# A change to a kernel

A Trainium2 kernel in raw Bass. Each change is traced through the code before it is run; then its result is given, and at the end why.

## The kernel

This version passes the check below. Parts that the changes do not touch are left out, as marked.

~~~python
import concourse.bass as bass
from concourse import mybir
from contextlib import ExitStack
from itertools import islice
def gnn_program(nc, x, src, dst, etype, W_emb, b_emb, bases, w_coe, self_loop, bn_gamma, bn_beta,
                bn_mean, bn_var, comp, basis, root, bias1, gat_w, att_src, att_dst, gat_bias, out):
    f32, bf16, i32, u8 = mybir.dt.float32, mybir.dt.bfloat16, mybir.dt.int32, mybir.dt.uint8
    ALU, ACT, AX = mybir.AluOpType, mybir.ActivationFunctionType, mybir.AxisListType
    P = 128
    N, D = x.shape
    E = src.shape[0]
    R = comp.shape[0]
# ... lines 13 to 24 left out
    GRP = [[(t, min(4, T - t)) for t in range(0, T, 4)]] * 4
    NG = [len(g) for g in GRP]
    FIRST = [sum(NG[:l]) for l in range(5)]
# ... lines 28 to 30 left out
    SUB = 3
    NSUB = NT // SUB
    assert NSUB * SUB == NT
    SW = SUB * D
    REST = N - NT * P
    RING = 4
    XRING = 3
    DENSE_STEPS = range(-2, NSUB + 5)
    OFF_B0 = 0
    OFF_B1 = OFF_B0 + D
    OFF_B2 = OFF_B1 + D
    BRW = OFF_B2 + D
    ctx = ExitStack()
    with ctx:
        def sb(name, shape, dt=f32):
            return ctx.enter_context(nc.sbuf_tensor(name, shape, dt))
        def sem(name):
            return ctx.enter_context(nc.semaphore(name))
# ... lines 49 to 61 left out
        sm_d = dram("sm_d", (N, 1), i32)
# ... lines 63 to 70 left out
        G = sb("G", [P, T * D])
        g3 = G[:, :].rearrange("p (t f) -> p t f", f=D)
# ... lines 73 to 77 left out
        XT, XDT, SUM, HT, (HM, ST) = ([EW[:, (2 * i + k) * 512:(2 * i + k + 1) * 512] for k in range(2)] for i in range(5))
        XS = (HM, ST)
        OT = [CBM[:, k * 512:(k + 1) * 512] for k in range(4)]
        XB = [sb(f"XB{k}", [P, SW]) for k in range(XRING)]
        Z = [sb(f"Z{k}", [P, SW]) for k in range(RING)]
# ... lines 83 to 90 stand in the diff
        V = [sb("V0", [P, B * D]), sb("V1", [P, B * D]), sb("V2", [P, R * D])]
# ... lines 92 to 97 stand in the diff
        TYP = [sb(f"TYP{k}", [P, 512], u8) for k in range(2)]
        KC = sb("KC", [P, D + 1])
# ... lines 100 to 102 left out
        src_i = sb("src_i", [P, T], i32)
        lead_i = sb("lead_i", [P, T], i32)
        slot_i = sb("slot_i", [P, T], i32)
# ... lines 106 to 122 left out
        (Wemb, rt, gbb, attb, wcb, slf, sc, vt, wT, wbc, BR, BRV, Cm, IM, tmp, FBC, fld, bs, bn4) = places(
            CBM, P, [D, D, D, 2 * D, 2 * R * B, 2 * D, 2 * D, 2 * D, 2 * D, 2 * P, BRW, B * D, P, D, D, 2 * T, 2 * T, 2 * B * D, 8 * D])
# ... lines 125 to 152 left out
            CBM[:, 2 * T * H:], T, [H * P] * 6 + [H * T] * 4 + [T] * 2 + [P] * 2 + [H] * 2 + [2 * H] * 2 + [T])
        EA, ESR = places(xT3, P, [T * H] * 2)
        AS, = places(V[2], P, [T * H])
        DG, CX, PN, PF, CM = (DG0, DG1), (CX0, CX1), (PN0, PN1), (PF0, PF1), (CM0, CM1)
        BK = [ctx.enter_context(nc.psum_tensor(f"BK{k}", [P, 512], f32)) for k in range(8)]
        edge_tiles_set, edges_loaded, weights_loaded = sem("edge_tiles_set"), sem("edges_loaded"), sem("weights_loaded")
        ident_ready, edge_prep, edge_columns, carry_masks = (sem(n) for n in ("ident_ready", "edge_prep", "edge_columns", "carry_masks"))
        indices_ready, index_consts, table_filled = (sem(n) for n in ("indices_ready", "index_consts", "table_filled"))
        flags_ready, flags_stored, flags_loaded = (sem(n) for n in ("flags_ready", "flags_stored", "flags_loaded"))
        places_zeroed, count_ends, counts_carried = (sem(n) for n in ("places_zeroed", "count_ends", "counts_carried"))
        coefs_ready, coefs_stored, coefs1_ready, coefs1_stored = (sem(n) for n in ("coefs_ready", "coefs_stored", "coefs1_ready", "coefs1_stored"))
        parts_ready, bias_parts, bias_parts_stored = sem("parts_ready"), sem("bias_parts"), sem("bias_parts_stored")
        weight_products, act_weights, dve_weights = (sem(n) for n in ("weight_products", "act_weights", "dve_weights"))
        dense_weights, dense_products, bias_ready = (sem(n) for n in ("dense_weights", "dense_products", "bias_ready"))
        blocks_zeroed, bases_loaded, bases_combined, parts_taken, parts_stored, parts_moved, relation_done = (
            sem(n) for n in ("blocks_zeroed", "bases_loaded", "bases_combined", "parts_taken", "parts_stored", "parts_moved", "relation_done"))
        pool_tick, dve_order = sem("pool_tick"), sem("dve_order")
        slots_set, slots_found = sem("slots_set"), sem("slots_found")
        gathered = [sem(f"gathered{k}") for k in range(8)]
        x_loaded = [sem(f"x_loaded{k}") for k in range(XRING)]
        out_stored = [sem(f"out_stored{k}") for k in range(RING)]
        x_transposed, xT_copied, h1_made, hT_ready, h2_made = (sem(n) for n in ("x_transposed", "xT_copied", "h1_made", "hT_ready", "h2_made"))
        p_ready, p_squared, q_made, z_ready, z_squared, out_ready = (sem(n) for n in ("p_ready", "p_squared", "q_made", "z_ready", "z_squared", "out_ready"))
        y_mean2, y_variance, y_deviation, y_scale = (sem(n) for n in ("y_mean2", "y_variance", "y_deviation", "y_scale"))
        z_variance, z_deviation, z_scale = (sem(n) for n in ("z_variance", "z_deviation", "z_scale"))
        src_transposed, srcT_ready, dst_transposed, dstT_ready = (sem(n) for n in ("src_transposed", "srcT_ready", "dst_transposed", "dstT_ready"))
        coefs_loaded = [sem(f"coefs_loaded{k}") for k in range(3)]
        types_loaded = [sem(f"types_loaded{k}") for k in range(2)]
        typed_rows, half_used, scores_taken, scores_summed = (sem(n) for n in ("typed_rows", "half_used", "scores_taken", "scores_summed"))
        coefs_applied, products_made, sums_ready, nodesT_ready = (sem(n) for n in ("coefs_applied", "products_made", "sums_ready", "nodesT_ready"))
        rows_made, rows_taken, back_made, back_taken, masked = (sem(n) for n in ("rows_made", "rows_taken", "back_made", "back_taken", "masked"))
        bias_rows = [sem(f"bias_rows{k}") for k in range(2)]
        nodesT_stored = sem("nodesT_stored")
        nodesT_loaded = [sem(f"nodesT_loaded{k}") for k in range(2)]
        x_kept = [sem(f"x_kept{k}") for k in range(4)]
        x_back = [sem(f"x_back{k}") for k in range(2)]
        table_stored = sem("table_stored")
        y_stored = sem("y_stored")
        stats_ready, deviations_ready, shift_ready, rows_normal = (sem(n) for n in ("stats_ready", "deviations_ready", "shift_ready", "rows_normal"))
        attention_pe, attention_act, attention_dve = (sem(n) for n in ("attention_pe", "attention_act", "attention_dve"))
        node_parts, node_ends, edges_weighted = (sem(n) for n in ("node_parts", "node_ends", "edges_weighted"))
        weighted, weightedT, sums_back, finals_loaded = sem("weighted"), sem("weightedT"), sem("sums_back"), [sem(f"finals_loaded{k}") for k in range(2)]
        final_stats, final_deviations, final_shift, final_rows = (sem(n) for n in ("final_stats", "final_deviations", "final_shift", "final_rows"))
        scattered = [sem(f"scattered{k}") for k in range(4)]
        def schedule():
            ks = iter(DENSE_STEPS)
# ... lines 199 to 209 left out
            rest = list(ks)
# ... lines 211 to 214 left out
        DENSE = {0: lambda s: 3 if s < 12 else 1, "relations": 0, "between": (0, 13, 2), 1: lambda s: 1 + int(s % 3 == 0), 2: lambda s: 0}
        ITEMS = schedule()
        def first_products(s):
            ks = [k for kind, l, i, steps in ITEMS for k in steps if (l, i) <= (2, s) and kind != "scores"]
            return min(ks[-1] + 2, NSUB + 1)
# ... lines 220 to 225 stand in the diff
        def group(l, g):
            t0, w = GRP[l][g]
            return FIRST[l] + g, t0, w, w * P
# ... lines 229 to 234 left out
        BATCHES = ([(kind, g) for g in range(NG[0]) for kind in ("x", "node")]
# ... lines 236 to 238 left out
        for i, (kind, g) in enumerate(BATCHES):
# ... lines 240 to 242 left out
        def landed(eng, kind, g):
            s, _, after = GATHER[kind, g]
            eng.wait_ge(s, after)
        def bc_mid(a, n):
            return a.unsqueeze(1).broadcast_to([a.shape[0], n, a.shape[1]])
        def bc_in(a, n):
            return a.unsqueeze(2).broadcast_to([a.shape[0], a.shape[1], n])
        def cut(a, f):
            return a.rearrange("p (b f) -> p b f", f=f)
# ... lines 252 to 271 left out
        def _(sp):
# ... lines 273 to 287 left out
            def dense(k):
                if (a := sub(k, 1)) and a[0] + XRING <= NSUB:
                    q, _, _ = a
                    sp.wait_ge(x_transposed, q + 1)
                    load_x(q + XRING)
                if (a := sub(k, -4)):
                    q, y, _ = a
                    sp.wait_ge(out_ready, q + 1)
                    if q == NSUB:
                        sp.dma_start(out[NT * P:N, :], Z[y][P - REST:P, 0:D]).then_inc(out_stored[y], 16)
# ... lines 298 to 333 left out
            def load_coefficients(l, g):
                n, t0, w, c = group(l, g)
                buf, done, _ = ring_of(n)
                sp.dma_start(cut(buf[:, 0:B * c], c), bcast(cb_d[l][:, t0 * P:t0 * P + c])).then_inc(done, 16)
            def load_types(g):
# ... lines 339 to 342 left out
                else:
                    sp.wait_ge(products_made, FIRST[2])
                sp.dma_start(TYP[k][:, 0:c], bcast(ty_d[0, t0 * P:t0 * P + c])).then_inc(types_loaded[k], 16)
                sp.dma_start(CI[k][:, 0:c], bcast(ci_d[0, t0 * P:t0 * P + c])).then_inc(types_loaded[k], 16)
            def next_coefficients(l, s):
                for g in ((0, 1) if l == 0 and s == -1 else (s + 2,)):
                    n = FIRST[l] + g
                    if n < FIRST[2] and (s >= 0 or l == 0) and s < NG[l]:
                        if n >= 3:
                            sp.wait_ge(products_made, n - 2)
# ... lines 353 to 355 left out
            def before(l, s):
# ... lines 357 to 366 left out
                if l == 0:
                    if s >= 1:
                        sp.wait_ge(products_made, n - 1)
# ... lines 370 to 372 left out
                    sp.dma_start(xs_d[t0 * P:t0 * P + c, :].rearrange("(t p) f -> p t f", p=P),
                                 g3[:, t0:t0 + w, :]).then_inc(x_kept[(s + 1) % 4], 16)
                if l == 1:
                    sp.wait_ge(products_made, n - 1)
# ... lines 377 to 383 left out
                    if s >= 1:
                        sp.wait_ge(rows_taken, n - 1)
                    sp.dma_start(cut(XS[k][:, 0:c], D), xs_d[t0 * P:t0 * P + c, :].rearrange("(t p) f -> p t f", p=P)
                                 ).then_inc(x_back[k], 16)
            def after(l, s):
                if l == 0 and 0 <= s - 1 < NG[l]:
                    n, t0, w, c = group(l, s - 1)
                    sp.wait_ge(masked, n + 1)
                    sp.dma_start(hT_d[:, t0 * P:t0 * P + c], HM[:, 0:c]).then_inc(nodesT_stored, 16)
                if l != 1 and 0 <= s - 1 < NG[l]:
                    n, t0, w, c = group(l, s - 1)
                    sp.wait_ge(back_taken, n + 1)
                    tab = h_d if l == 0 else l_d
                    sp.dma_start(tab[t0 * P:t0 * P + c, :].rearrange("(t p) f -> p t f", p=P),
                                 cut(ST[:, 0:c], D)).then_inc(table_stored, 16)
                if l == 1 and 0 <= s - 2 < NG[l]:
                    n, t0, w, c = group(l, s - 2)
                    sp.wait_ge(rows_normal, s)
                    sp.dma_start(y_d[t0 * P:t0 * P + c, :].rearrange("(t p) f -> p t f", p=P),
                                 xd3[:, t0:t0 + w, :]).then_inc(y_stored, 16)
            for kind, l, s, steps in ITEMS:
                if kind == "relations":
                    sp.wait_ge(coefs1_ready, 1)
# ... lines 407 to 415 stand in the diff
                n, t0, w, c = group(3, g)
                if g >= 2:
                    sp.wait_ge(weighted, g - 1)
                sp.dma_start(cut(XDT[g % 2][:, 0:c], D), l_d[t0 * P:t0 * P + c, :].rearrange("(t p) f -> p t f", p=P)
                             ).then_inc(finals_loaded[g % 2], 16)
        @block.gpsimd
        def _(g_):
# ... lines 423 to 429 left out
            g_.memset(ones3[:, :], 1.0).then_inc(pool_tick, 1)
# ... lines 431 to 438 left out
            g_.dma_start(sm_d[0:NT * P, :].rearrange("(p j) o -> p (j o)", p=P), big_i[:, 0:NT]).then_inc(table_filled, 16)
# ... lines 440 to 446 left out
            node_bound = g_.to_reg(N - 1)
            slot_bound = g_.to_reg(EP - 1)
            g_.wait_ge(indices_ready, 1)
            def gather(kind, g, table, idx, to, bound):
                s, before, _ = GATHER[kind, g]
                if before:
                    g_.wait_ge(s, before)
                for t in range(GRP[LAYER[kind]][g][0], sum(GRP[LAYER[kind]][g])):
                    g_.indirect_dma_start(
                        out=to[:, t, :], out_offset=None, in_=table,
                        in_offset=bass.IndirectOffsetOnAxis(ap=idx[:, t:t + 1], axis=0),
                        bounds_check=bound, oob_is_err=False).then_inc(s, 16)
# ... lines 459 to 465 left out
            for t in range(T):
                g_.indirect_dma_start(
                    out=sm_d, out_offset=bass.IndirectOffsetOnAxis(ap=lead_i[:, t:t + 1], axis=0),
                    in_=iota_i[:, t:t + 1], in_offset=None,
                    bounds_check=node_bound, oob_is_err=False).then_inc(slots_set, 16)
            g_.wait_ge(slots_set, T * 16)
            g_.wait_ge(flags_stored, 32)
            g_.wait_ge(relation_done, 3)
            for g in range(HALF - 3, NG[0]):
                first_gathers(g)
            def look_up(t):
                g_.indirect_dma_start(
# ... lines 478 to 484 stand in the diff
            g_.wait_ge(rows_taken, FIRST[1])
            g_.wait_ge(table_stored, NG[0] * 16)
            for g in range(NG[1]):
                if g >= EARLY:
                    g_.wait_ge(slots_found, sum(GRP[1][g]) * 16)
                gather("h", g, h_d, slot_i, g3, slot_bound)
                if EARLY + g < NG[1]:
                    t0, w = GRP[1][EARLY + g]
                    for t in range(t0, t0 + w):
                        look_up(t)
            g_.wait_ge(rows_normal, NG[1] + 1)
            g_.wait_ge(y_stored, NG[1] * 16)
            for g in range(NG[2]):
                gather("y", g, y_d, slot_i, g3, slot_bound)
            g_.wait_ge(rows_taken, FIRST[3])
            g_.wait_ge(table_stored, (NG[0] + NG[2]) * 16)
            for g in range(NG[2]):
                gather("l", g, l_d, slot_i, g3, slot_bound)
            for y in range(RING):
                g_.wait_ge(out_stored[y], len(range(y, NSUB + 1, RING)) * 16)
            for g in range(NG[3]):
                n, t0, w, c = group(3, g)
                g_.wait_ge(final_rows, g + 1)
                for t in range(w):
                    g_.indirect_dma_start(
                        out=out, out_offset=bass.IndirectOffsetOnAxis(ap=lead_i[:, t0 + t:t0 + t + 1], axis=0),
                        in_=OT[g % 4][:, t * D:(t + 1) * D], in_offset=None,
                        bounds_check=node_bound, oob_is_err=False).then_inc(scattered[g % 4], 16)
            for k in range(4):
                g_.wait_ge(scattered[k], sum(GRP[3][g][1] for g in range(k, NG[3], 4)) * 16)
        @block.tensor
        def _(pe):
# ... lines 517 to 546 left out
            nc.tensor.transpose(BK[4][:, 0:D], BR[:, OFF_B0:OFF_B0 + D], ident[:, :])
            nc.tensor.transpose(BK[4][:, D:2 * D], BR[:, OFF_B1:OFF_B1 + D], ident[:, :])
            nc.tensor.transpose(BK[4][:, 2 * D:3 * D], BR[:, OFF_B2:OFF_B2 + D], ident[:, :]).then_inc(weight_products, 1)
# ... lines 550 to 552 left out
            nc.tensor.matmul(BK[6][:, 0:1], M[0][:, :], b1p[:, :], start=True, stop=True).then_inc(dense_products, 1)
            pe.wait_ge(bias_ready, (3 + 3) * 16)
            pe.wait_ge(dense_weights, 7)
            def dense(k):
# ... lines 557 to 571 stand in the diff
                    q, y, n = a
                    pe.wait_ge(x_loaded[q % XRING], q // XRING * 16 + 16)
# ... lines 574 to 578 left out
                if (a := sub(k, 1)):
# ... lines 580 to 585 left out
                    nc.tensor.matmul(BK[5][:, 0:n * D], M[0][:, :], xT[q % 3][:, 0:n * D], start=True, stop=True).then_inc(h1_made, 1)
                if (a := sub(k, 0)):
# ... lines 588 to 591 left out
                    nc.tensor.matmul(BK[6][:, 0:n * D], M[1][:, :], hT[q % 2][:, 0:n * D], start=True, stop=True).then_inc(h2_made, 1)
            def transposes(l, g):
# ... lines 594 to 599 stand in the diff
                if l == 1:
                    return
# ... lines 602 to 607 left out
                if n >= 3:
                    pe.wait_ge(back_taken, FIRST[l] + max(g - 2, 0))
# ... lines 610 to 612 left out
            def messages(l, g):
# ... lines 614 to 632 left out
                else:
                    cb = cut(ring_of(n)[0][:, 0:B * c], c)
                    pe.wait_ge(coefs_applied, n + 1)
                    for b in range(B):
                        last = nc.tensor.matmul(u, V[l][:, b * D:(b + 1) * D], cb[:, b, :], start=False, stop=(b == B - 1))
                last.then_inc(products_made, 1)
# ... lines 639 to 650 stand in the diff
                pe.wait_ge(nodesT_ready, n + 1)
                pe.wait_ge(back_taken, n)
                if l != 1:
                    pe.wait_ge(dstT_ready, dst_count(l, min(g + 2, NG[l] - 1)) + 1)
                for t in range(w):
                    last = nc.tensor.transpose(BK[1][:, t * P:(t + 1) * P], HT[n % 2][:, t * P:(t + 1) * P], ident[:, :])
                if l == 2:
                    pe.wait_ge(hT_ready, first_products(g + 1))
                    for t in range(w):
                        o = SW + 2 * H * t
                        last = nc.tensor.matmul(BK[5][:, o:o + 2 * H], HT[n % 2][:, t * P:(t + 1) * P], A8[:, :],
                                                start=True, stop=True)
                last.then_inc(back_made, 1)
            for kind, l, s, steps in ITEMS:
                if kind == "relations":
                    pe.wait_ge(parts_moved, PART * 16)
# ... lines 667 to 678 stand in the diff
                    last.then_inc(weight_products, 1)
                    pe.wait_ge(relation_done, 2)
                if kind == "step":
                    if s + 1 < NG[l]:
# ... lines 683 to 688 stand in the diff
                    pe.wait_ge(attention_dve, 1)
                    pe.wait_ge(back_taken, FIRST[3])
# ... lines 691 to 695 left out
                    nc.tensor.transpose(BK[3][0:T, P + T:P + 2 * T], mk_out[:, :], ident[0:T, 0:T]).then_inc(node_parts, 1)
                if kind == "scores" and s == 4:
# ... lines 698 to 706 stand in the diff
            pe.wait_ge(scores_summed, NG[2])
            pe.wait_ge(attention_dve, 2)
# ... lines 709 to 747 left out
        def _(act):
# ... lines 749 to 752 left out
            for j in range(PART):
                act.dma_start(CB[j * R:(j + 1) * R, j * NB:(j + 1) * NB], comp).then_inc(bases_loaded, 16)
                act.dma_start(cut(BT[j * NB:(j + 1) * NB, :], D), basis[:, j * IP:(j + 1) * IP, :]).then_inc(bases_loaded, 16)
# ... lines 756 to 762 stand in the diff
                    q, y, n = a
                    act.wait_ge(y_variance, q + 1)
                    if q >= 2:
                        act.wait_ge(y_scale, q - 1)
                    nc.scalar.activation(sd1[q % 2][:, 0:n], var1[q % 2][:, 0:n], ACT.Sqrt, bias=eps[:, 0:1]).then_inc(y_deviation, 1)
                if (a := sub(k, -1)):
                    q, y, n = a
                    act.wait_ge(p_ready, q + 1)
                    nc.scalar.activation(p2[q % 2][:, 0:n * D], pT[q % 3][:, 0:n * D], ACT.Square).then_inc(p_squared, 1)
# ... lines 772 to 777 left out
                if (a := sub(k, 1)):
# ... lines 779 to 782 left out
                    nc.scalar.activation(hT[q % 2][:, 0:n * D], BK[5][:, 0:n * D], ACT.Relu, bias=b0c[:, 0:1]).then_inc(hT_ready, 1)
                if (a := sub(k, -3)):
                    q, y, n = a
                    act.wait_ge(z_variance, q + 1)
                    if q >= 2:
                        act.wait_ge(z_scale, q - 1)
                    nc.scalar.activation(sd2[q % 2][:, 0:n], zv[q % 2][:, 0:n], ACT.Sqrt, bias=eps[:, 0:1]).then_inc(z_deviation, 1)
                if (a := sub(k, -4)):
                    q, y, n = a
                    act.wait_ge(z_scale, q + 1)
# ... lines 793 to 795 left out
                    last.then_inc(out_ready, 1)
                if (a := sub(k, -2)):
                    q, y, n = a
                    act.wait_ge(z_ready, q + 1)
                    if q >= 2:
                        act.wait_ge(z_variance, q - 1)
                    nc.scalar.activation(z2[q % 2][:, 0:n * D], Z[y][:, 0:n * D], ACT.Square, scale=D ** -0.5).then_inc(z_squared, 1)
# ... lines 803 to 813 left out
            def transposed(l, g):
                n, t0, w, c = group(l, g)
                act.wait_ge(src_transposed, n + 1)
                nc.scalar.copy(XT[n % 2][:, 0:c], BK[0][:, 0:c]).then_inc(srcT_ready, 1)
# ... lines 818 to 820 left out
            def nodes(l, g):
                n, t0, w, c = group(l, g)
                act.wait_ge(sums_ready, n + 1)
                if n >= 2:
                    act.wait_ge(back_made, n - 1)
                    act.wait_ge(masked, min(n - 1, NG[0]))
                nc.scalar.activation(HT[n % 2][:, 0:c], SUM[n % 2][:, 0:c], ACT.Identity if l == 2 else ACT.Relu,
                                     bias=(b0e, b1p, b2c)[l][:, 0:1]).then_inc(nodesT_ready, 1)
            def take_rows(l, g):
                n, t0, w, c = group(l, g)
# ... lines 831 to 838 stand in the diff
                if dst_count(l, g):
                    act.wait_ge(table_stored, dst_count(l, g) * 16)
                if l == 2:
                    nc.scalar.copy(ADS.rearrange("p (h t) -> p t h", t=T)[:, t0:t0 + w, :],
                                   cut(BK[5][:, SW:SW + 2 * H * w], 2 * H)).then_inc(scores_taken, 1)
                nc.scalar.copy(ST[:, 0:c], BK[1][:, 0:c]).then_inc(back_taken, 1)
            def batch(j):
                lo = 0 if j < NG[1] else 4
                hi = 4 + GRP[1][j - 1][1] if j else GRP[1][j][1]
# ... lines 848 to 864 left out
            for kind, l, s, steps in ITEMS:
                if kind == "relations":
# ... lines 867 to 873 left out
                    nc.scalar.activation(XD[:, LATE * D:LATE_END * D], ident[:, 0:1].broadcast_to([P, (LATE_END - LATE) * D]),
                                         ACT.Copy, scale=0.0).then_inc(relation_done, 1)
                if kind == "step":
                    if s + 1 < NG[l]:
# ... lines 878 to 893 stand in the diff
            nc.scalar.activation(AL, AL, ACT.Exp)
            nc.scalar.activation(SF, SF, ACT.Exp).then_inc(attention_act, 1)
# ... lines 896 to 898 left out
            for g in range(0, NG[3] + 1):
                if g >= 1:
                    j, (_, w) = g - 1, GRP[3][g - 1]
                    i = j % 2 * 4
                    act.wait_ge(final_shift, g)
                    if j >= 4:
                        act.wait_ge(scattered[j % 4], sum(GRP[3][k][1] for k in range(j % 4, j, 4)) * 16)
# ... lines 906 to 915 left out
        def _(v):
# ... lines 917 to 931 left out
            nc.vector.scalar_tensor_tensor(out=lead, in0=fnx, scalar=float(BIG), in1=ef[:, 0:P],
                                           op0=ALU.mult, op1=ALU.add).then_inc(edge_prep, 1)
# ... lines 934 to 954 left out
            nc.vector.tensor_copy(ufl[:, R:2 * R], cut(F, P)[:, :, P - 1]).then_inc(count_ends, 1)
# ... lines 956 to 1006 left out
            nc.vector.tensor_tensor(cut(BRV, D), cut(BK[3][:, :], D), bc_mid(sc[:, 0:D], B), ALU.mult)
            nc.vector.tensor_tensor(M[0][:, :], BK[2][:, 0:D], sc[:, 0:D], ALU.mult)
            nc.vector.tensor_copy(M[2][:, :], BK[2][:, 2 * D:3 * D])
            nc.vector.tensor_tensor(BR[:, OFF_B0:OFF_B0 + D], BK[2][:, D:2 * D], sc[:, 0:D], ALU.mult)
            nc.vector.tensor_copy(BR[:, OFF_B1:OFF_B1 + D], vt[:, D:2 * D])
            nc.vector.tensor_tensor(attb[:, 0:D], attS[:, :], attb[:, D:2 * D], ALU.add)
            link(nc.vector.tensor_tensor(BR[:, OFF_B2:OFF_B2 + D], BK[2][:, 3 * D:4 * D], gbb, ALU.add))
            link(nc.vector.tensor_tensor(BR[:, OFF_B0:OFF_B0 + D], BR[:, OFF_B0:OFF_B0 + D], vt[:, 0:D], ALU.add))
            for a, m, to in ((ident[:, :], 0, A8[:, 0:H]), (ident[:, :], 1, A8[:, H:2 * H]), (gbb, 0, C8[:, 0:H]), (gbb, 0, C8[:, H:2 * H])):
                link(nc.vector.tensor_tensor(tmp, a, attb[:, m * D:(m + 1) * D], ALU.mult))
# ... lines 1017 to 1022 stand in the diff
            split(BRH, BRV[0:1, :], rest_b, bias_parts)
            link(nc.vector.tensor_copy(B3h[:, 0:BRW], BR[0:1, :]))
            nc.vector.tensor_tensor(bsp, BR[0:1, :], B3h[:, 0:BRW], ALU.subtract).then_inc(dve_weights, 2)
# ... lines 1026 to 1038 left out
            link(nc.vector.tensor_reduce(mean1[:, 1:2], BK[5][:, 0:D], AX.X, ALU.add))
            link(nc.vector.tensor_scalar(mean1[:, 1:2], mean1[:, 1:2], 1.0 / D, None, ALU.mult))
            nc.vector.memset(KC[:, D:D + 1], 1.0 / D)
            nc.vector.tensor_scalar(KC[:, 0:D], BK[5][:, 0:D], mean1[:, 1:2], None, ALU.subtract).then_inc(dense_weights, 1)
            v.wait_ge(dense_products, 2)
            nc.vector.tensor_tensor(b0c[:, :], b0e[:, :], BK[6][:, 0:1], ALU.subtract).then_inc(dense_weights, 1)
            def dense(k):
                a, b, c = sub(k, 0), sub(k, -2), sub(k, -3)
# ... lines 1047 to 1053 stand in the diff
                    v.wait_ge(z_squared, q + 1)
                    if q >= 2:
                        v.wait_ge(z_deviation, q - 1)
                    nc.vector.tensor_reduce(zv[q % 2][:, 0:n], cut(z2[q % 2][:, 0:n * D], D), AX.X, ALU.add).then_inc(z_variance, 1)
                if b:
                    q, y, n = b
                    v.wait_ge(y_deviation, q + 1)
                    nc.vector.reciprocal(rs1[q % 2][:, 0:n], sd1[q % 2][:, 0:n]).then_inc(y_scale, 1)
                if b:
                    q, y, n = b
                    v.wait_ge(y_scale, q + 1)
# ... lines 1065 to 1079 stand in the diff
                    if q >= 3:
# ... lines 1081 to 1086 stand in the diff
                cb = cut(buf[:, 0:B * c], c)
                v.wait_ge(done, value)
                v.wait_ge(srcT_ready, n + 1)
                nc.vector.tensor_tensor(cb, cb, bc_mid(XT[n % 2][:, 0:c], B), ALU.mult).then_inc(coefs_applied, 1)
            def rows_by_type(g):
                n, t0, w, c = group(2, g)
                v.wait_ge(types_loaded[g % 2], (g // 2 + 1) * 32)
                v.wait_ge(srcT_ready, n + 1)
                if g:
                    v.wait_ge(typed_rows, R * g)
                link(nc.vector.tensor_tensor(HM[:, 0:c], XT[n % 2][:, 0:c], CI[g % 2][:, 0:c], ALU.mult))
                for r in range(R):
                    q = g * 2 + r // B
                    if q < 3:
                        v.wait_ge(products_made, FIRST[2])
                    elif r % B == 0:
                        if q % 2:
                            v.wait_ge(half_used, (q - 3) // 2 + 1)
                        else:
# ... lines 1106 to 1111 stand in the diff
                if g >= 2:
                    v.wait_ge(scores_summed, g - 1)
                link(nc.vector.tensor_tensor(cut(XT[g % 2][:, 0:c], D), g3[:, t0:t0 + w, :], bc_mid(attS[:, :], w), ALU.mult))
                nc.vector.tensor_reduce(AS.rearrange("p (h t) -> p t h", t=T)[:, t0:t0 + w, :],
                                        XT[g % 2][:, 0:c].rearrange("p (t h d) -> p t h d", h=H, d=HD), AX.X, ALU.add).then_inc(scores_summed, 1)
            def segment_sums(l, g, source):
                n, t0, w, c = group(l, g)
                first = 0.0
                if g:
                    v.wait_ge(sums_ready, n)
# ... lines 1122 to 1127 stand in the diff
                if g:
                    v.wait_ge(nodesT_stored, g * 16)
                nc.vector.scalar_tensor_tensor(out=HM[:, 0:c], in0=FLG[:, t0 * P + 1:t0 * P + 1 + c], scalar=0.0,
                                               in1=HT[n % 2][:, 0:c], op0=ALU.is_equal, op1=ALU.mult).then_inc(masked, 1)
            def shift(j):
                lo, hi = (0 if j < NG[1] else 4), (4 + GRP[1][j - 1][1] if j else GRP[1][j][1])
# ... lines 1134 to 1136 left out
                link(nc.vector.reciprocal(rs[:, lo:hi], sd[:, lo:hi]))
# ... lines 1138 to 1142 left out
            def residual_rows(j):
                tiles_ = []
                if j < NG[1]:
                    n, t0, w, c = group(1, j)
                    v.wait_ge(rows_made, n + 1)
                    v.wait_ge(x_back[j % 2], (j // 2 + 1) * 16)
                    nc.vector.scalar_tensor_tensor(out=g3[:, t0:t0 + w, :], in0=cut(BK[3][:, 0:c], D), scalar=0.0,
                                                   in1=cut(XS[j % 2][:, 0:c], D), op0=ALU.max, op1=ALU.add).then_inc(rows_taken, 1)
                    tiles_ += [(g3[:, t0 + t, :], t) for t in range(w)]
                if j:
                    n, t0, w, c = group(1, j - 1)
                    v.wait_ge(back_made, n + 1)
                    nc.vector.tensor_tensor(xd3[:, t0:t0 + w, :], cut(BK[1][:, 0:c], D), xd3[:, t0:t0 + w, :], ALU.add).then_inc(back_taken, 1)
                    tiles_ += [(xd3[:, t0 + t, :], 4 + t) for t in range(w)]
                if j < NG[1]:
                    v.wait_ge(rows_taken, FIRST[1] + j + 1)
                if j:
                    v.wait_ge(back_taken, FIRST[1] + j)
# ... lines 1161 to 1168 left out
            def node_scores(part):
                own_score, node_score = VAL[:, H * T:2 * H * T], VAL[:, 0:H * T]
                if part == 0:
                    v.wait_ge(back_taken, FIRST[3])
# ... lines 1173 to 1175 left out
                    nc.vector.tensor_tensor(hT3(VAL), hT3(VAL), bc_mid(repm[:, :], 2 * H), ALU.mult).then_inc(attention_dve, 1)
# ... lines 1177 to 1181 left out
                elif part == 1:
# ... lines 1183 to 1192 left out
                    nc.vector.tensor_copy(CE[:, H:2 * H], cut(SF, P)[:, :, 0]).then_inc(node_ends, 1)
                else:
                    v.wait_ge(node_parts, 2)
                    link(nc.vector.tensor_copy(CO, BK[2][0:T, 0:2 * H]))
                    for k, a in enumerate((BA, SF)):
                        for h in range(H):
                            o = a[:, h * P:(h + 1) * P]
                            last = nc.vector.scalar_tensor_tensor(out=o, in0=lf[:, :], scalar=CO[:, k * H + h:k * H + h + 1], in1=o,
                                                                  op0=ALU.mult, op1=ALU.add)
                    link(last)
                    link(nc.vector.scalar_tensor_tensor(out=cut(BA, P), in0=bc_mid(own[:, :], H), scalar=NEG, in1=cut(BA, P),
                                                        op0=ALU.mult, op1=ALU.add))
                    v.sem_inc(attention_dve, 1)
            v.wait_ge(flags_loaded, 16)
            for kind, l, s, steps in ITEMS:
                if kind == "step":
                    if l == 0 and 0 <= s < 4:
                        edge_coefficients(TM, OHU, wcb1[:, :], 2 * s)
# ... lines 1211 to 1233 stand in the diff
                    residual_rows(s)
                if kind == "scores" and s:
                    if s == 1:
                        v.wait_ge(rows_made, FIRST[3])
                        v.wait_ge(products_made, FIRST[3])
# ... lines 1239 to 1267 left out
            nc.vector.tensor_copy(CE[:, 0:H], cut(FM, P)[:, :, P - 1]).then_inc(attention_dve, 1)
# ... lines 1269 to 1282 left out
            nc.vector.tensor_copy(CE[:, 0:H], cut(BM, P)[:, :, 0]).then_inc(attention_dve, 1)
# ... lines 1284 to 1347 left out
~~~

## The check

Each version is built for the chip and then run in the instruction-level simulator with its race detector on. The run must end, and the outputs must be finite and agree with the reference within bounds. A version can fail by a data race, a semaphore race, a deadlock, NaN or inf, wrong values, a read of memory that it has not written, or a refusal by the build. The simulator fills memory that was never written with NaN and refuses most reads of bytes that still belong to an earlier tile.

## Change 1, to the kernel above

~~~diff
--- before.py
+++ after.py
@@ -83,8 +83,9 @@
         xT3, pT3 = sb("xT3", [P, 3 * SW]), sb("pT3", [P, 3 * SW])
         xT, pT = ([a[:, k * SW:(k + 1) * SW] for k in range(3)] for a in (xT3, pT3))
         hT, p2, z2 = ([sb(f"{n}{k}", [P, SW]) for k in range(2)] for n in ("hT", "p2_", "z2_"))
-        m2, var1, sd1, rs1, zv, sd2, rs2 = ([sb(f"{n}_{k}", [P, SUB]) for k in range(2)]
-                                            for n in ("m2", "var1", "sd1", "rs1", "zv", "sd2", "rs2"))
+        small = sb("small", [P, 14 * SUB])
+        m2, var1, sd1, rs1, zv, sd2, rs2 = ([small[:, (2 * i + k) * SUB:(2 * i + k + 1) * SUB] for k in range(2)]
+                                            for i in range(7))
         ident = sb("ident", [P, P])
         ones3 = sb("ones3", [3, P], bf16)
         eps = sb("eps", [P, 1])
@@ -92,6 +93,7 @@
         M = [sb(f"M{l}", [P, D]) for l in range(3)]
         BVH = sb("BVH", [8 * B, D], bf16)
         A8 = sb("A8", [P, 2 * H])
+        B2R = sb("B2R", [P, D])
         C8 = sb("C8", [P, 2 * H])
         attS = sb("attS", [P, D])
         gw = sb("gw", [P, D])
@@ -220,6 +222,10 @@
         def scored(k):
             l, s = next((l, s) for kind, l, s, steps in ITEMS if k in steps)
             return 0 if l < 2 else min(max(s - 1, 0), NG[2]) if l == 2 else NG[2]
+        TURNS = {k - 2 for kind, l, i, steps in ITEMS for k in steps if l == 0 or (kind, l) == ("between", 1)}
+        OTHER_BANK = [q for q in sorted(TURNS) if q >= 0 and q % 2]
+        def norm_bank(q):
+            return BK[3] if q in OTHER_BANK else BK[7]
         def sub(k, o):
             q = k + o
             return (q, q % RING, SUB if q < NSUB else 1) if 0 <= q <= NSUB else None
@@ -407,9 +413,11 @@
                     sp.dma_start(cb_d[1].rearrange("b (t e) -> t b e", e=P), cut(TM, P)).then_inc(coefs1_stored, 16)
                 if kind == "step":
                     before(l, s)
+                if kind == "step" and l == 0:
+                    after(l, s)
                 for k in steps:
                     dense(k)
-                if kind == "step":
+                if kind == "step" and l:
                     after(l, s)
             sp.wait_ge(table_stored, (NG[0] + NG[2]) * 16)
             for g in range(NG[3]):
@@ -478,7 +486,7 @@
                     out=slot_i[:, t:t + 1], out_offset=None, in_=sm_d,
                     in_offset=bass.IndirectOffsetOnAxis(ap=src_i[:, t:t + 1], axis=0),
                     bounds_check=node_bound, oob_is_err=False).then_inc(slots_found, 16)
-            EARLY = 12
+            EARLY = 6
             for t in range(GRP[1][EARLY][0]):
                 look_up(t)
             g_.wait_ge(slots_found, GRP[1][EARLY][0] * 16)
@@ -557,15 +565,16 @@
                 if (a := sub(k, -2)):
                     q, y, n = a
                     pe.wait_ge(p_ready, q + 1)
-                    if q >= 1:
-                        pe.wait_ge(z_ready, q)
+                    bank = norm_bank(q)
+                    if (same := [j for j in range(q) if norm_bank(j) is bank]):
+                        pe.wait_ge(z_ready, same[-1] + 1)
                     for t in range(n):
-                        nc.tensor.matmul(BK[7][:, t * (D + 1):(t + 1) * (D + 1)], pT[q % 3][:, t * D:(t + 1) * D], KC[:, :],
+                        nc.tensor.matmul(bank[:, t * (D + 1):(t + 1) * (D + 1)], pT[q % 3][:, t * D:(t + 1) * D], KC[:, :],
                                          start=True, stop=True)
                     pe.wait_ge(p_squared, q + 1)
                     for t in range(n):
                         o = SUB * (D + 1) + t
-                        last = nc.tensor.matmul(BK[7][:, o:o + 1], p2[q % 2][:, t * D:(t + 1) * D], KC[:, D:D + 1],
+                        last = nc.tensor.matmul(bank[:, o:o + 1], p2[q % 2][:, t * D:(t + 1) * D], KC[:, D:D + 1],
                                                 start=True, stop=True)
                     last.then_inc(q_made, 1)
                 if (a := sub(k, 2)):
@@ -594,6 +603,10 @@
                 n, t0, w, c = group(l, g)
                 landed(pe, ("x", "h", "y")[l], g)
                 pe.wait_ge(srcT_ready, n)
+                if l == 0 and g >= 2:
+                    pe.wait_ge(rows_taken, g - 1)
+                if l == 1 and g == 0:
+                    pe.wait_ge(rows_taken, FIRST[1])
                 for t in range(w):
                     last = nc.tensor.transpose(BK[0][:, t * P:(t + 1) * P], g3[:, t0 + t, :], ident[:, :])
                 last.then_inc(src_transposed, 1)
@@ -639,12 +652,16 @@
             def rows(l, g):
                 n, t0, w, c = group(l, g)
                 b = B3[:, (OFF_B0, OFF_B1, OFF_B2)[l]:][:, 0:D]
-                pe.wait_ge(srcT_ready, n + 1)
+                pe.wait_ge(srcT_ready, min(n + 2, NG[0]) if l == 0 else n + 1)
                 pe.wait_ge(rows_taken, n)
-                nc.tensor.matmul(BK[3][:, 0:c], ones3[:, :], bc_mid(b, w), start=True, stop=False)
+                if l == 1 and g == 0:
+                    pe.wait_ge(z_ready, OTHER_BANK[-1] + 1)
+                bank = BK[3] if l else BK[0]
+                if l != 2:
+                    nc.tensor.matmul(bank[:, 0:c], ones3[:, :], bc_mid(b, w), start=True, stop=False)
                 for t in range(w):
-                    last = nc.tensor.matmul(BK[3][:, t * D:(t + 1) * D], XT[n % 2][:, t * P:(t + 1) * P], M[l][:, :],
-                                            start=False, stop=(t == w - 1))
+                    last = nc.tensor.matmul(bank[:, t * D:(t + 1) * D], XT[n % 2][:, t * P:(t + 1) * P], M[l][:, :],
+                                            start=(l == 2), stop=(l == 2 or t == w - 1))
                 last.then_inc(rows_made, 1)
             def back(l, g):
                 n, t0, w, c = group(l, g)
@@ -667,12 +684,13 @@
                     pe.wait_ge(srcT_ready, s + 1)
                     pe.wait_ge(dstT_ready, s + 1)
                     pe.wait_ge(back_taken, s - 1)
+                    pe.wait_ge(rows_taken, s)
                     for r in range(R):
                         last = nc.tensor.transpose(BK[r // 4][:, r % 4 * D:(r % 4 + 1) * D], Wr[:, r * D:(r + 1) * D], ident[:, :])
                     last.then_inc(weight_products, 1)
                     pe.wait_ge(act_weights, 4)
                     pe.wait_ge(sums_ready, s)
-                    pe.wait_ge(rows_taken, s)
+                    pe.wait_ge(z_ready, max(q for q in OTHER_BANK if q <= max(k for _, l_, s_, ks in ITEMS for k in ks if (l_, s_) < (0, s)) - 2) + 1)
                     for r in range(R):
                         last = nc.tensor.matmul(BK[2 + r // 4][:, r % 4 * D:(r % 4 + 1) * D], WrT[:, r * D:(r + 1) * D], gw[:, :],
                                                 start=True, stop=True)
@@ -683,6 +701,10 @@
                         transposes(l, s + 1)
                     if 0 <= s < NG[l]:
                         messages(l, s)
+                    if l == 0 and 0 <= s < NG[0]:
+                        rows(l, s)
+                    if l == 0 and 0 <= s - 1 < NG[0]:
+                        back(l, s - 1)
                 for k in steps:
                     dense(k)
                 if kind == "scores" and s == 2:
@@ -698,9 +720,9 @@
                     pe.wait_ge(node_ends, 1)
                     nc.tensor.matmul(BK[2][0:T, 0:2 * H], mk_out[:, :], CE[:, :], start=True, stop=True).then_inc(node_parts, 1)
                 if kind == "step":
-                    if l != 1 and 0 <= s - 1 < NG[l]:
+                    if l == 2 and 0 <= s - 1 < NG[l]:
                         back(l, s - 1)
-                    if 0 <= s < NG[l]:
+                    if l and 0 <= s < NG[l]:
                         rows(l, s)
                     if l == 1 and 0 <= s - 1 < NG[l]:
                         back(l, s - 1)
@@ -756,7 +778,7 @@
             def dense(k):
                 if (a := sub(k, -2)):
                     q, y, n = a
-                    mean = BK[7][:, 0:n * (D + 1)].rearrange("p (t f) -> p t f", f=D + 1)[:, :, D]
+                    mean = norm_bank(q)[:, 0:n * (D + 1)].rearrange("p (t f) -> p t f", f=D + 1)[:, :, D]
                     act.wait_ge(q_made, q + 1)
                     nc.scalar.activation(m2[q % 2][:, 0:n], mean, ACT.Square).then_inc(y_mean2, 1)
                 if (a := sub(k, -2)):
@@ -831,8 +853,7 @@
                 act.wait_ge(rows_made, n + 1)
                 if l == 0:
                     act.wait_ge(x_kept[g % 4], (g // 4 + 1) * 16)
-                nc.scalar.activation(g3[:, t0:t0 + w, :], cut(BK[3][:, 0:c], D), ACT.Copy if l == 2 else ACT.Relu
-                                     ).then_inc(rows_taken, 1)
+                nc.scalar.activation(g3[:, t0:t0 + w, :], cut(BK[0][:, 0:c], D), ACT.Relu).then_inc(rows_taken, 1)
             def take_back(l, g):
                 n, t0, w, c = group(l, g)
                 act.wait_ge(back_made, n + 1)
@@ -878,16 +899,20 @@
                         transposed(l, s + 1)
                     if l == 1 and 0 <= s - 1 <= NG[1]:
                         deviation(s - 1)
+                    if l == 0 and 0 <= s < NG[0]:
+                        take_rows(l, s)
+                    if l == 0 and 0 <= s - 1 < NG[0]:
+                        take_back(l, s - 1)
+                    if l == 0 and 0 <= s < NG[0]:
+                        nodes(l, s)
                 for i, k in enumerate(steps or [None]):
                     if k is not None:
                         dense(k)
-                    if i == 0 and kind == "step" and 0 <= s < NG[l]:
+                    if i == 0 and kind == "step" and l and 0 <= s < NG[l]:
                         nodes(l, s)
                 if kind == "step":
-                    if l != 1 and 0 <= s - 1 < NG[l]:
+                    if l == 2 and 0 <= s - 1 < NG[l]:
                         take_back(l, s - 1)
-                    if l != 1 and 0 <= s < NG[l]:
-                        take_rows(l, s)
                     if l == 1 and 0 <= s - 1 <= NG[1]:
                         normalize(s - 1)
             act.wait_ge(attention_dve, 4)
@@ -1017,6 +1042,7 @@
                 link(nc.vector.tensor_reduce(to, cut(tmp, HD), AX.X, ALU.add))
             nc.vector.tensor_scalar(Cm, ident[:, :], -1.0 / P, None, ALU.add).then_inc(dense_weights, 1)
             nc.vector.tensor_tensor(IM, M[2][:, :], ident[:, :], ALU.add).then_inc(dense_weights, 1)
+            nc.vector.tensor_copy(B2R[:, :], BR[:, OFF_B2:OFF_B2 + D])
             link(nc.vector.tensor_reduce(mean1[:, 0:1], BR[:, OFF_B2:OFF_B2 + D], AX.X, ALU.add))
             link(nc.vector.tensor_scalar(mean1[:, 0:1], mean1[:, 0:1], 1.0 / D, None, ALU.mult))
             nc.vector.tensor_scalar(bcB[:, :], BR[:, OFF_B2:OFF_B2 + D], mean1[:, 0:1], None, ALU.subtract).then_inc(dense_weights, 1)
@@ -1047,7 +1073,7 @@
                 if b:
                     q, y, n = b
                     v.wait_ge(y_mean2, q + 1)
-                    nc.vector.tensor_tensor(var1[q % 2][:, 0:n], BK[7][:, SUB * (D + 1):SUB * (D + 1) + n], m2[q % 2][:, 0:n],
+                    nc.vector.tensor_tensor(var1[q % 2][:, 0:n], norm_bank(q)[:, SUB * (D + 1):SUB * (D + 1) + n], m2[q % 2][:, 0:n],
                                             ALU.subtract).then_inc(y_variance, 1)
                 if c:
                     q, y, n = c
@@ -1065,15 +1091,9 @@
                     if q >= RING:
                         v.wait_ge(out_stored[y], q // RING * 16)
                     for t in range(n):
-                        last = nc.vector.scalar_tensor_tensor(out=Z[y][:, t * D:(t + 1) * D], in0=BK[7][:, t * (D + 1):t * (D + 1) + D],
+                        last = nc.vector.scalar_tensor_tensor(out=Z[y][:, t * D:(t + 1) * D], in0=norm_bank(q)[:, t * (D + 1):t * (D + 1) + D],
                                                               scalar=rs1[q % 2][:, t:t + 1], in1=bcB[:, :], op0=ALU.mult, op1=ALU.add)
                     last.then_inc(z_ready, 1)
-                if c:
-                    q, y, n = c
-                    v.wait_ge(z_deviation, q + 1)
-                    if q >= 2:
-                        v.wait_ge(out_ready, q - 1)
-                    nc.vector.reciprocal(rs2[q % 2][:, 0:n], sd2[q % 2][:, 0:n]).then_inc(z_scale, 1)
                 if a:
                     q, y, n = a
                     v.wait_ge(h2_made, q + 1)
@@ -1081,6 +1101,12 @@
                         v.wait_ge(q_made, q - 2)
                     nc.vector.scalar_tensor_tensor(out=pT[q % 3][:, 0:n * D], in0=BK[6][:, 0:n * D], scalar=b1n[:, 0:1],
                                                    in1=xT[q % 3][:, 0:n * D], op0=ALU.max, op1=ALU.add).then_inc(p_ready, 1)
+                if c:
+                    q, y, n = c
+                    v.wait_ge(z_deviation, q + 1)
+                    if q >= 2:
+                        v.wait_ge(out_ready, q - 1)
+                    nc.vector.reciprocal(rs2[q % 2][:, 0:n], sd2[q % 2][:, 0:n]).then_inc(z_scale, 1)
             def apply_coefficients(l, g):
                 n, t0, w, c = group(l, g)
                 buf, done, value = ring_of(n)
@@ -1106,6 +1132,10 @@
                             v.wait_ge(products_made, FIRST[2] + (q - 3) // 2 + 1)
                     nc.vector.scalar_tensor_tensor(out=TYPED[q % 3][:, r % B * 512:r % B * 512 + c], in0=TYP[g % 2][:, 0:c], scalar=float(r),
                                                    in1=HM[:, 0:c], op0=ALU.is_equal, op1=ALU.mult).then_inc(typed_rows, 1)
+            def biased_rows(g):
+                n, t0, w, c = group(2, g)
+                v.wait_ge(rows_made, n + 1)
+                nc.vector.tensor_tensor(g3[:, t0:t0 + w, :], cut(BK[3][:, 0:c], D), bc_mid(B2R[:, :], w), ALU.add).then_inc(rows_taken, 1)
             def source_scores(g):
                 n, t0, w, c = group(2, g)
                 landed(v, "l", g)
@@ -1122,6 +1152,12 @@
                     first = SUM[(n - 1) % 2][:, GRP[l][g - 1][1] * P - 1:GRP[l][g - 1][1] * P]
                 nc.vector.tensor_tensor_scan(SUM[n % 2][:, 0:c], FLG[:, t0 * P:t0 * P + c], source, first,
                                              ALU.mult, ALU.add).then_inc(sums_ready, 1)
+            def message_sums(l, g):
+                n, t0, w, c = group(l, g)
+                v.wait_ge(products_made, n + 1)
+                if n >= 2:
+                    v.wait_ge(nodesT_ready, n - 1)
+                segment_sums(l, g, BK[2][:, 0:c])
             def mask_nodes(g):
                 n, t0, w, c = group(0, g)
                 v.wait_ge(nodesT_ready, n + 1)
@@ -1211,23 +1247,21 @@
                         edge_coefficients(TM, OHU, wcb1[:, :], 2 * s + 1)
                         if s == 3:
                             nc.vector.tensor_tensor(cut(TM, P), cut(TM, P), bc_mid(nrm_late, B), ALU.mult).then_inc(coefs1_ready, 1)
+                    if l == 2 and 0 <= s - 1 < NG[2]:
+                        biased_rows(s - 1)
                     if s + 1 < NG[l]:
                         if l < 2:
                             apply_coefficients(l, s + 1)
                         else:
                             rows_by_type(s + 1)
+                    if 0 <= s < NG[l]:
+                        message_sums(l, s)
+                    if l == 0 and 0 <= s - 1 < NG[l]:
+                        mask_nodes(s - 1)
                 for i, k in enumerate(steps or [None]):
                     if k is not None:
                         dense(k)
                     if i == 0 and kind == "step":
-                        if 0 <= s < NG[l]:
-                            n, _, _, c = group(l, s)
-                            v.wait_ge(products_made, n + 1)
-                            if n >= 2:
-                                v.wait_ge(nodesT_ready, n - 1)
-                            segment_sums(l, s, BK[2][:, 0:c])
-                        if l == 0 and 0 <= s - 1 < NG[l]:
-                            mask_nodes(s - 1)
                         if l == 1 and 0 <= s - 1 <= NG[1]:
                             shift(s - 1)
                 if kind == "step" and l == 1 and 0 <= s <= NG[1]:
~~~

### Trace

1. The hunks in order.
 - `small` replaces fourteen `[P, SUB]` tensors by slices.
 - `B2R` is a new [P, D] tensor.
 - `TURNS`, `OTHER_BANK` and `norm_bank` place odd `q` in BK[3] or BK[7].
 - SP layer 0 runs `after` before `dense`.
 - `EARLY` goes from 12 to 6 (`slots_found`, `slot_i`).
 - PE norm matmuls use `bank` and a new `z_ready` wait.
 - `transposes` gains `rows_taken` waits.
 - `rows` uses BK[0] in layer 0 and has no bias matmul in layer 2.
 - In relations the `rows_taken` wait moves up and a `z_ready` wait is added.
 - PE and ACT layer 0 work moves before `dense`; ACT drops layer 2 `take_rows`.
 - DVE writes `B2R`, reads `norm_bank`, does `rs2` after `pT`, gains `biased_rows` and `message_sums`, and runs the latter before `dense`.

2. `small`: index (2i+k)*SUB with i to 6 and k to 1 ends at 14*3 = 42 columns, the exact width. Slices are disjoint and each keeps its writer. `B2R` adds 512 bytes per partition while fourteen small allocations become one of 168 bytes. Growth is small.

3. BK[0] in layer 0. Does a row product meet a transpose?
 - PE step 0 issues `transposes(0,1)`, then `rows(0,0)`, which waits `srcT_ready` >= 2, so ACT has copied both groups out.
 - `transposes(0,2)` waits `rows_taken` >= 1, so group 0 rows have left BK[0].
 - At g=7: `transposes` waits 6, and `rows(0,6)` waits `srcT_ready` 8.
 - Last: `rows(0,NG-1)` waits min(NG+1, NG) = NG, and `transposes(1,0)` waits `rows_taken` >= `FIRST[1]` = NG.
 Every handover is waited both ways.

4. Can those waits form a cycle? ACT step s does `transposed(s+1)`, `take_rows(s)`, `take_back(s-1)`, `nodes(s)`. PE does `transposes(s+1)`, `messages(s)`, `rows(s)`, `back(s-1)`.
 - `transposes(s+1)` needs `take_rows(s-1)`, one ACT step back.
 - `rows(s)` needs `transposed(s+1)`, first on ACT.
 - `back(s-1)` needs `nodes(s-1)`, one step back.
 - `nodes(s)` needs `message_sums(s)`; DVE reaches it after `apply_coefficients(s+1)`, which needs `srcT_ready` s+2, already made.
 - `mask_nodes(s-1)` needs `nodes(s-1)` and stores of groups up to s-2, issued by SP at step s-1.
 - SP `after(0,s)` needs `masked` s and `back_taken` s, both before dense on their engines.
 - `take_rows(s)` needs `x_kept` of group s, sent in `before(0,s-1)`.
 No dependence points forward.

5. XT reuse: group n+2 overwrites XT[n%2], which `rows(n)` reads. `transposes(n+2)` waits `rows_taken` n+1, and `messages(n)`, earlier on PE, waited `coefs_applied` n+1. Both readers are finished.

6. Norm banks. Take q=4 in BK[7]: `same[-1]` is 2, so the wait is `z_ready` >= 3, the last reader of that bank. q=5 in BK[3] waits >= 4. z follows `rs1`, which follows `y_deviation`, `y_variance` and `y_mean2`, so the ACT mean read and DVE variance read are also behind it. After the turns end, odd q returns to BK[7] and `same[-1]` picks the previous BK[7] user. PE, ACT and DVE call one function of q, so values match.

7. Does the looser `z_ready` expose `p2` or `m2`? ACT writes `p2` for q=k-1 after its own `q_made` wait for k-2, so reads of q-2 are done. `m2` and `var1` for q-2 were retired at the previous k by `y_variance` and `y_deviation`. No small buffer relied on the removed wait.

8. BK[3] against relations: matmuls there reach BK[2] and BK[3]. The new `z_ready` wait takes the largest odd q among steps of earlier items, plus 1, exactly its count. Transposes there write BK[0] and BK[1], guarded by the moved `rows_taken` s and `back_taken` s-1. PE then waits `relation_done` 2 before dense goes on. The draining lines are left out; the old rows relied on that same wait before writing BK[3].

9. BK[3] against layer 1: `rows(1,0)` waits `z_ready` >= `OTHER_BANK[-1]`+1. The lines that place ("between", 1) in ITEMS are left out. If it precedes layer 1, as the gate and three-entry tuple suggest, that z is already in every queue. If it followed, this would block; the printed lines do not decide it. Layer 1 steps are outside TURNS and stay in BK[7].

10. Prologue BK[3]: `BRV` is read by DVE before `dense_weights` reaches 7, and PE waits 7 before dense. The first odd q is 1, at k=3. Ordered.

11. Layer 2 rows: each t has `start=True` over its own 128 columns of BK[3]. The Trainium skill's PSUM page says `first_mm` clears bits, not data, over the bank; nothing accumulates here, so earlier columns survive. Does the bias survive? `B2R` copies `BR[:, OFF_B2...]` after its linked add; `bcB` uses the same rows on all partitions, so they are already broadcast. `biased_rows` adds it once, with one PSUM input and one SBUF input, writing fp32 SBUF.

12. `biased_rows` order: DVE at step s takes group s-1, made by PE at the end of step s-1. `rows(2,s)` waits `rows_taken` n. The last runs at s = NG[2], before node scores, whose PE use of BK[3] waits `attention_dve` 1. `rows_taken` increments stay ordered across ACT and DVE, because `rows(1,0)` waits the layer 0 total before DVE's first. Removing ACT's layer 2 copy leaves the same total.

13. DVE `rs2` after `pT`: ACT needs `z_scale` of q=k-4 in its dense(k), produced by DVE at k-1. `h2_made` for k does not need `rs2` of the same k. `z_deviation` comes from ACT in the same k, which waits only on `zv`. No loop results.

14. `EARLY` 6: 24 tiles are looked up and fully waited. Then g=6 waits (24+4)*16 = 448 while lookups for groups up to 11 are outstanding on the same semaphore. Could later ones fill it? The Trainium skill's DMA page warns of exactly such sharing. The version at 12 waits in the same shape when T exceeds 52, with later groups outstanding; T is in a left-out line. This access is not closed by printed lines and stays a risk. The lookup set is complete: 0..5, then 6+g.

15. Weighing: bank sharing, counts and the bias move close. The residual risks are the partial `slots_found` wait and the unseen place of the "between" item. The riskiest new access is the odd norm product in BK[3], closed by `pe.wait_ge(z_ready, OTHER_BANK[-1] + 1)` and its twin in relations. The forecast is a pass.

Verdict before the run: it passes the check (chance of passing: 75 in 100).

### Result

The version failed with a semaphore race.

~~~text
SemaphoreRace: Pool (I-1702) waits for semaphore $139 slots_found >= 448, which can be met by Pool (I-1652) (incremented it to 400), Pool (I-1653) (incremented it to 416), Pool (I-1654) (incremented it to 432), Pool (I-1655) (incremented it to 448) and also by Pool (I-1697) (incremented it to 720), Pool (I-1698) (incremented it to 736), Pool (I-1699) (incremented it to 752), Pool (I-1700) (incremented it to 768): on hardware the wait may pass after either.
~~~

## Trying a fix

Step 14 found it: with `EARLY` at 6, the g=6 wait for 448 counts lookups for group 6 (400 to 448), while those for group 11 (720 to 768) are already issued on `slots_found`. The wait must count every lookup issued before it.

~~~diff
--- before.py
+++ after.py
@@ -495,5 +495,5 @@
             for g in range(NG[1]):
                 if g >= EARLY:
-                    g_.wait_ge(slots_found, sum(GRP[1][g]) * 16)
+                    g_.wait_ge(slots_found, sum(GRP[1][min(EARLY + g, NG[1]) - 1]) * 16)
                 gather("h", g, h_d, slot_i, g3, slot_bound)
                 if EARLY + g < NG[1]:
~~~

At g=6 the wait becomes 768, the sum of all lookups issued so far. Each later wait again names every issued lookup, capped at the last group, and further lookups are ordered after it. No wait exceeds what has been issued, so no deadlock arises, and `EARLY` stays 6. The risk is a second fault hidden behind this one, in the BK[3] sharing or the reordered layer 0 work. Chance of passing: 80 in 100.

The patched version passed the check.

The run confirms that asking for every issued lookup removes the race with `EARLY` at 6; not run on a chip. It cures the fault but adds more order than needed: `gather("h", 6, ...)` now also waits for groups 7 to 11, giving up that overlap, and `gather("h", 7, ...)` waits for group 12, which is issued just before it. "The wait must count every lookup issued before it" is too strong, since separate semaphores for the groups in flight would also do.

## Why change 1 failed

While the DMAs that a wait counts can still be in flight, another DMA's increment on that semaphore is safe only when ordered after the wait, or after the increments it counted. Lookups of groups 7 to 11 were neither. The message names the four lookups of group 11; those of groups 7 to 10 were issued in the same way with no wait on `slots_found` between, and the issue order of DMAs does not order their completion increments. The version before the change passed the check. On a chip, `gather("h", 6, ...)` could read old `slot_i` columns.

The trace in hindsight. Step 14 went wrong at its close. It had the right place and the right number, and cited the skill's warning. It then left the access as "a risk" because the earlier version "waits in the same shape when T exceeds 52", with T unprinted.

The code bounds T from below. The passing kernel evaluates `GRP[1][EARLY][0]` with `EARLY = 12`, so layer 1 has at least 13 groups and T is at least 49. Groups 7 to 11 therefore exist and are in flight at the wait for group 6, whatever T is exactly.

Step 15 then ranked a violation fixed by issue order as merely residual and forecast a pass. The bank sharing that it called the riskiest new access met no contradiction: the patched version leaves those lines alone and passed.

One detail of step 13 is wrong but harmless. ACT's `z_deviation` does not wait only on `zv`: for `q >= 2` it also has `act.wait_ge(z_scale, q - 1)`, which needs only the `rs2` of `q - 2` and so closes no loop.

To carry over. When a prefetch depth is cut, list at each partial wait every DMA already issued on that semaphore but not yet waited for. If later ones can supply the increments while the counted ones can still be in flight, the wait is ambiguous, even when the same line was safe at the old depth.
